# A change to a kernel

A Trainium2 kernel in raw Bass. Each change is traced through the code before it is run; then its result is given, and at the end why.

## The inputs

From the reference program:

~~~python
kernel_name = 'mk_flamingo_gated_d1_seqx_r4_f1eb8e'
~~~

The reference program's inputs, by name, type and shape:

~~~text
x: float32 [4, 1024, 256]
ctx_1024: float32 [4, 77, 256]
mask_Bx1xSxS2_if1: int32 [4, 1, 1024, 77]
g_xattn: float32 [1]
g_ffn: float32 [1]
L0_xattn_w_q: float32 [256, 256]
L0_xattn_b_q: float32 [256]
L0_xattn_w_k: float32 [256, 256]
L0_xattn_b_k: float32 [256]
L0_xattn_w_v: float32 [256, 256]
L0_xattn_b_v: float32 [256]
L0_xattn_w_o: float32 [256, 256]
L0_xattn_b_o: float32 [256]
L0_ffn_gate_w: float32 [4, 256]
L0_ffn_eg: float32 [4, 688, 256]
L0_ffn_eu: float32 [4, 688, 256]
L0_ffn_ed: float32 [4, 256, 688]
L0_ffn_sg: float32 [688, 256]
L0_ffn_su: float32 [688, 256]
L0_ffn_sd: float32 [256, 688]
~~~

## The kernel

This version passes the check below. Parts that the changes do not touch are left out, as marked.

~~~python
import concourse.bass as bass
from concourse import mybir
from contextlib import ExitStack
fp32 = mybir.dt.float32
f32r = mybir.dt.float32r
i32 = mybir.dt.int32
u8 = mybir.dt.uint8
ALU = mybir.AluOpType
ACT = mybir.ActivationFunctionType
AX = mybir.AxisListType
P = 128
B, S, H = 4, 1024, 256
SK = 77
NH, DH = 16, 16
N = B * S
NT = N // P
UT = 2
NU = NT // UT
# ... lines 19 to 24 left out
E = 4
EPS = 1e-5
TOPK = 2
FF = 688
FC = -(-FF // P)
# ... lines 30 to 37 left out
NE = N * TOPK // P
EG = 8
NSP = NS + 1
LAST_UP = (FC - 1) * P + LO_AT
SGU = LAST_UP + FT
FIRST = 4
LATE = (NU + 2 - FIRST) // 2
# ... lines 45 to 57 left out
        self.nc, self.at, self.end = nc, at, end
    def sb(self, name, shape, dt=fp32):
        size = 4
        for n in shape[1:]:
            size *= n
        size = -(-size // 32) * 32
        assert self.at + size <= self.end, (name, self.at, size, self.end)
        t = self.nc.alloc_sbuf_tensor_at(name, shape, dt, offset=self.at)
        self.at += size
        return t
# ... lines 68 to 102 left out
def routed(nc, v, sem, place, banks):
# ... lines 104 to 106 left out
    sb = Home(nc, *place["ring"]).sb
# ... lines 108 to 112 left out
    sb = Home(nc, *place["rows"]).sb
    hid = sb("hid", [P, FC * P])
# ... lines 115 to 118 left out
    (s_xT, s_xhi, s_xlo, s_gu, s_sil, s_hid, s_hT, s_hhi, s_hlo, s_y, s_yo, s_pad,
     s_get_at, s_add_at, s_add) = (sem("f" + n) for n in names)
    s_gat = [sem(f"fs_gat{k}") for k in range(2)]
    s_dup = sem("fs_dup")
    s_turn = sem("fs_turn")
# ... lines 124 to 131 left out
    def wait(eng, s, val):
        if isinstance(val, int) and val <= 0:
            return
        eng.wait_ge(s, val)
    def settle(eng):
        eng.sem_inc(s_turn, 1)
# ... lines 138 to 146 left out
    def on_gpsimd(pool, s_rows_out):
        gather = gathers(pool)
        def add(j, k):
# ... lines 150 to 155 left out
            pool.indirect_dma_start(out, bass.IndirectOffsetOnAxis(add_at[k][:, :], 0),
                                    yout[k][:, :], None, compute_op=ALU.add).then_inc(s_add, 16)
# ... lines 158 to 173 left out
    def x_high(act):
        def x_hi(j):
            act.wait_ge(s_xT, j + 1)
            wait(act, s_gu, j)
            act.activation(fxT[0][:, :, :], p_x[:, 0:KC * P].rearrange("p (c t) -> p c t", t=P),
                           ACT.Copy).then_inc(s_xhi, 1)
        return x_hi
    def on_scalar(act):
        x_hi = x_high(act)
        def step(j, k):
# ... lines 184 to 191 left out
            act.activation(hT[0][:, 4:FC, :], p_h[1][:, 0:2 * P].rearrange("p (c t) -> p c t", t=P),
                           ACT.Copy).then_inc(s_hhi, 1)
# ... lines 194 to 200 left out
    def on_vector(dve):
        x_lo = x_low(dve)
        nc.vector.memset(hid[:, FF:FC * P], 0.0).then_inc(s_pad, 1)
        def result(j, k):
            dve.wait_ge(s_y, j + 1)
            wait(dve, s_add, 16 * (j - 1))
            nc.vector.tensor_scalar(yout[k][:, :], p_y[:, 0:H], slots[:, bass.ds(j, 1)], None,
                                    ALU.mult).then_inc(s_yo, 1)
        def step(j, k):
# ... lines 210 to 212 left out
            nc.vector.tensor_tensor(hid[:, 0:FF], p_gu[:, FF:2 * FF], sil[:, :], ALU.mult).then_inc(s_hid, 1)
            nc.vector.tensor_tensor(hid[:, (FC - 1) * P + LO_AT:(FC - 1) * P + LO_AT + FT],
                                    p_gu[:, 2 * FF - FT:2 * FF], sil[:, FF - FT:FF], ALU.mult).then_inc(s_dup, 1)
# ... lines 216 to 235 left out
    def on_tensor(pe):
# ... lines 237 to 247 left out
        def down(j, e):
# ... lines 249 to 257 left out
            last.then_inc(s_y, 1)
        def hidden_T(j):
            pe.wait_ge(s_hid, j + 1)
# ... lines 261 to 288 left out
def attend_share_route(nc, v):
# ... lines 290 to 297 left out
    with st:
        def ps(name, shape, dt=fp32):
            return st.enter_context(nc.psum_tensor(name, shape, dt))
        def sem(name):
            return st.enter_context(nc.semaphore(name))
# ... lines 303 to 307 left out
        sb = Home(nc, AT[0], AT[0] + 3 * GU1).sb
# ... lines 309 to 312 left out
        sb = Home(nc, AT[1], AT[1] + 3 * GU1).sb
# ... lines 314 to 316 left out
        sb = Home(nc, AT[2], AT[2] + 3 * WD1).sb
# ... lines 318 to 320 left out
        sb = Home(nc, AT[3], AT[3] + 2 * WD1).sb
# ... lines 322 to 326 left out
        sb = Home(nc, AT[3] + 2 * WD1, AT[3] + 3 * WD1).sb
        xn = sb("xn", [P, 2, UT, H])
        oT = sb("oT", [P, KC, UT * P])
        at_row, at_val = [], []
        for k in range(2):
            sb = Home(nc, AT[k] + 2 * GU1, AT[k] + 3 * GU1).sb
            at_row.append(sb(f"at_row{k}", [P, EG, P], f32r))
            at_val.append(sb(f"at_val{k}", [P, EG, 3, NSP], f32r))
        sb = Home(nc, AT[2] + 2 * WD1, AT[2] + 3 * WD1).sb
# ... lines 336 to 343 stand in the diff
        pro = Home(nc, rest.at, rest.at + 6144)
        hT = [sb("shT_hi", [P, FC, UT * P], f32r)]
        ctxT = pro.sb("ctxT", [P, KC, B * SK])
        wk = pro.sb("wk", [P, KC, H])
        pro = Home(nc, rest.at, rest.at + 5120)
# ... lines 349 to 352 left out
        pro = Home(nc, rest.at, rest.at + 4096)
        yout = sb("syout", [P, 2, UT, H])
        zeros = pro.sb("zeros", [P, H])
        rows_at_home = rest.at
# ... lines 357 to 384 left out
        sb = over.sb
# ... lines 386 to 391 left out
        pr = sb("pr", [P, NT, E])
        left = sb("left", [P, NT, E])
        eq = sb("eq", [P, NT, E])
        pick = [sb(f"pick{k}", [P, NT, E]) for k in range(TOPK)]
# ... lines 396 to 398 left out
        taken, top1, top2, den, one_row = (sb(n, [P, NT]) for n in ("taken", "top1", "top2", "den", "one_row"))
# ... lines 400 to 404 left out
        w_parts = [sb(f"w_{s}", [P, NE], f32r) for s in ("hi", "lo")]
        tile_at, te, hit = (sb(n, [1, NS]) for n in ("tile_at", "te", "hit"))
        spare = sb("spare", [P, NS])
        p_s = ps("p_s", [P, 4, 512])
        p_t = ps("p_t", [P, 512])
        p_m = ps("p_m", [P, 512])
        p_f = [ps(f"p_f{k}", [P, 512]) for k in range(2)]
        s_ctx, s_wk, s_wv, s_wq, s_wo, s_gw, s_bias, s_tgb, s_init = (sem(n) for n in (
            "s_ctx", "s_wk", "s_wv", "s_wq", "s_wo", "s_gw", "s_bias", "s_tgb", "s_init"))
        s_x = [sem(f"s_x{k}") for k in range(XR)]
        s_x1st = [sem(f"s_x1st{k}") for k in range(XR)]
        s_mask = [sem(f"s_mask{k}") for k in range(2)]
        s_sraw = {k: sem(f"s_sraw_{k}") for k in "gud"}
        s_raw = [sem(f"s_raw{k}") for k in range(2)]
        s_xnst, s_xtst, s_xin, s_x1in, s_out, s_vblk = ([sem(f"{n}{k}") for k in range(2)] for n in (
            "s_xnst", "s_xtst", "s_xin", "s_x1in", "s_out", "s_vblk"))
        (s_id, s_own, s_zero, s_vzero, s_wpad, s_tail, s_const, s_ctxps, s_ctxT, s_gwps, s_gwT, s_kps, s_kT,
         s_khi, s_klo, s_vps, s_vall, s_kbhi, s_kblo, s_kbnext, s_tg, s_tgh, s_bog, s_z) = (sem(n) for n in (
             "s_id s_own s_zero s_vzero s_wpad s_tail s_const s_ctxps s_ctxT s_gwps s_gwT s_kps s_kT "
             "s_khi s_klo s_vps s_vall s_kbhi s_kblo s_kbnext s_tg s_tgh s_bog s_z").split())
        (s_bst1, s_mv1, s_ve1, s_pw1, s_rs1, s_xh, s_xb, s_xT, s_xTc, s_q, s_qhi, s_qlo, s_blind, s_S, s_cp, s_max,
         s_exp, s_rec, s_P, s_T, s_Tc, s_PV, s_oT, s_Wo, s_x1, s_bst2, s_mv2, s_ve2, s_pw2, s_rs2, s_xn, s_xnT,
         s_xnc, s_xnhi, s_xnlo, s_lg, s_lgc, s_F, s_th, s_ah, s_hid, s_hhi, s_hlo, s_hlast, s_D, s_y, s_wtr, s_whi,
         s_wlo) = (sem("m" + n) for n in (
             "s_bst1 s_mv1 s_ve1 s_pw1 s_rs1 s_xh s_xb s_xT s_xTc s_q s_qhi s_qlo s_blind s_S s_cp s_max "
             "s_exp s_rec s_P s_T s_Tc s_PV s_oT s_Wo s_x1 s_bst2 s_mv2 s_ve2 s_pw2 s_rs2 s_xn s_xnT "
             "s_xnc s_xnhi s_xnlo s_lg s_lgc s_F s_th s_ah s_hid s_hhi s_hlo s_hlast s_D s_y s_wtr s_whi "
             "s_wlo").split())
        s_turn = sem("s_turn_dve")
# ... lines 434 to 439 stand in the diff
                      (p_s[:, 0:GUB, :].rearrange("p b n -> p (b n)"), p_m, p_f, p_t))
        block = st.enter_context(nc.Block())
# ... lines 442 to 445 left out
        PER = sum(len(groups[m]) for m in "gud")
        PIECES = NE // EG
        def has(n):
            return 0 <= n < NU
        def wait(eng, s, val):
            if val > 0:
# ... lines 452 to 461 stand in the diff
            n = (i - FIRST) // 2
            if (i - FIRST) % 2:
# ... lines 464 to 476 left out
        def w_pieces(w, k, j, c0, cn, bank):
            whole = min(cn, FC - 1 - c0) * P
            if c0 + cn < FC:
                yield w[:, k, j * SGU + c0 * P:j * SGU + c0 * P + whole], bank[:, 0:whole]
            elif j == 0:
                yield w[:, k, c0 * P:FF], bank[:, 0:FF - c0 * P]
            else:
                yield w[:, k, SGU + c0 * P:SGU + c0 * P + whole], bank[:, 0:whole]
                yield w[:, k, LAST_UP:LAST_UP + FT], bank[:, whole:whole + FT]
        def e_group(G):
            e, r = divmod(G, PER)
# ... lines 488 to 490 left out
        def matrix_of(G):
            e, r = divmod(G, PER)
            return 3 * e + (r // len(GU) if r < 2 * len(GU) else 2)
        def groups_before(q):
            return q // 3 * PER + q % 3 * len(GU)
        def raw_count(q):
# ... lines 497 to 503 stand in the diff
            o = 0 if kind == "g" else FF
# ... lines 505 to 526 stand in the diff
        AFTER_UNIT = {q: unit_of(groups_before(q - 1) - 1) for q in range(2, 3 * E)}
        TAILS_AT = [AFTER[PER * e + PER - 1] - 2 for e in range(E - 1)]
        def columns(g):
            return slice(g * EG, (g + 1) * EG)
        @block.sync
        def _(sp):
# ... lines 533 to 562 left out
            def load_x1(n):
                sp.wait_ge(s_x1st[n % XR], 16 * (n // XR + 1))
                wait(sp, s_y, n - 1)
                sp.dma_start(x1in[:, n % 2, :, :].rearrange("p t h -> p (t h)"), x1_d[n]).then_inc(s_x1in[n % 2], 16)
            def store_y(n):
                sp.wait_ge(s_y, n + 1)
                sp.dma_start(o_u[:, n, :, :], yout[:, n % 2, :, :]).then_inc(s_out[n % 2], 16)
            def expert_matrix(q):
                if q < 2:
                    sp.wait_ge(s_wtr, PER)
# ... lines 573 to 600 left out
            def step(i):
# ... lines 602 to 606 left out
                odd = (i - FIRST) % 2
# ... lines 608 to 648 left out
        def _(pool):
            def rstd(n, k, s_mv, s_ve, s_pw, s_rs, s_used):
# ... lines 651 to 653 left out
                pool.tensor_tensor(rs[k][:, par, :], mv[k][:, par, :, 1], epst[:, :], ALU.add).then_inc(s_ve, 1)
                pool.tensor_tensor(nb[k][:, par, :], mv[k][:, par, :, 0], minus[:, :], ALU.mult).then_inc(s_ve, 1)
# ... lines 656 to 658 left out
                pool.tensor_tensor(nb[k][:, par, :], nb[k][:, par, :], rs[k][:, par, :], ALU.mult).then_inc(s_rs, 1)
# ... lines 660 to 663 left out
            def residual_bias(n):
# ... lines 665 to 668 left out
                pool.tensor_tensor(u, u, bog[:, :].unsqueeze(1).broadcast_to([P, UT, H]), ALU.add).then_inc(s_xb, 1)
            def normalise(n, j):
# ... lines 671 to 673 left out
                pool.tensor_tensor(pr_, pr_, rinv[:, t, m * HH:(m + 1) * HH].unsqueeze(2).broadcast_to([P, HH, SK]),
                                   ALU.mult).then_inc(s_P, 1)
            def key_block(b, s, m, done):
                return pool.tensor_tensor(
                    kblk[s][:, b % 2, m * HW:(m + 1) * HW].rearrange("p (h k) -> p h k", h=HH),
                    kTs[s][:, m, b * SK:(b + 1) * SK].unsqueeze(1).broadcast_to([P, HH, SK]),
                    own[:, :].unsqueeze(2).broadcast_to([P, HH, SK]), ALU.mult).then_inc(done, 1)
            def xn_lo(n):
                pool.wait_ge(s_xnhi, n + 1)
                pool.wait_ge(s_xin[n % 2], 16 * (n // 2 + 1))
                wait(pool, s_F, FC * (n - 1))
                pool.tensor_tensor(xns[1][:, n % 2, :, :], xin[:, n % 2, :, :], xns[0][:, n % 2, :, :],
                                   ALU.subtract).then_inc(s_xnlo, 1)
            def h_lo(n, c):
                pool.wait_ge(s_hhi, FC * n + c + 1)
                wait(pool, s_D, n)
                pool.tensor_tensor(hT[1][:, c, :], hid[:, c, :], hT[0][:, c, :], ALU.subtract).then_inc(s_hlo, 1)
# ... lines 691 to 724 left out
            def tails(e):
                q = 3 * e + 2
                pool.wait_ge(s_raw[q % 2], raw_count(q))
                if e == 0:
                    pool.wait_ge(s_wtr, PER)
                else:
                    pool.wait_ge(s_etr, PER * e)
# ... lines 732 to 753 left out
            def step(i):
                n = (i - FIRST) // 2
                odd = (i - FIRST) % 2
# ... lines 757 to 764 left out
                if i >= FIRST and odd:
# ... lines 766 to 769 left out
                if i >= FIRST and odd:
# ... lines 771 to 773 left out
                if i % UB in (1, 2) and i // UB + 1 < B:
                    b = i // UB + 1
                    wait(pool, s_S, 4 * UB * (b - 1))
                    for m in range(KC):
# ... lines 778 to 787 stand in the diff
            for i in range(NU + 2):
                step(i)
            route_consts()
            id_cols = ids[:, :, :].rearrange("p k t -> p (k t)")
            def values(g):
                shape = [P, EG, NSP]
                pool.wait_ge(s_til, g + 1)
                if g >= 2:
                    pool.wait_ge(s_spread, g - 1)
                pool.wait_ge(s_iota, 6)
                pool.tensor_tensor(at_val[g % 2][:, :, 0, :], at_til[g % 2][:, :, :],
                                   id_cols[:, columns(g)].unsqueeze(2).broadcast_to(shape), ALU.mult).then_inc(s_vid, 1)
                pool.tensor_tensor(at_val[g % 2][:, :, 2, :], at_til[g % 2][:, :, :],
# ... lines 801 to 809 stand in the diff
                if k == TABLE + 1:
                    pool.wait_ge(s_table, 4)
                    for par in range(2):
# ... lines 813 to 817 left out
            for n in range(LATE, NU):
                k = 7 * (n - LATE)
# ... lines 820 to 825 left out
                if has(n + 1):
                    xn_lo(n + 1)
# ... lines 828 to 836 left out
        def _(act):
# ... lines 838 to 854 left out
            def xT_copy(n):
                act.wait_ge(s_xT, n + 1)
                wait(act, s_q, n)
                act.activation(xT[:, :, :], cols(p_m[:, :]), ACT.Copy).then_inc(s_xTc, 1)
# ... lines 859 to 865 left out
            def exps(n, j, h0, h1):
# ... lines 867 to 871 left out
                for h in range(h0, h1):
                    hd = m * HH + h
                    col = (h % 4) * SK
# ... lines 875 to 877 left out
                if h1 == HH:
                    last.then_inc(s_exp, 1)
            def t_copy(n, g):
                act.wait_ge(s_T, 5 * n + g + 1)
                wait(act, s_PV, n)
                act.activation(pT[:, 2 * g:2 * g + 2, :], cols(p_t[:, :]), ACT.Copy).then_inc(s_Tc, 1)
            def o_copy(n):
                act.wait_ge(s_PV, n + 1)
                wait(act, s_Wo, n)
                act.activation(oT[:, :, :], cols(p_m[:, :]), ACT.Copy).then_inc(s_oT, 1)
            def xn_copy(n):
# ... lines 889 to 891 left out
                act.activation(xnT[:, n % 2, :, :], cols(p_m[:, :]), ACT.Copy).then_inc(s_xnc, 1)
            def lg_copy(n):
                act.wait_ge(s_lg, n + 1)
                act.activation(lg[:, UT * n:UT * (n + 1), :], p_m[:, 0:UT * E].rearrange("p (t e) -> p t e", t=UT),
                               ACT.Copy).then_inc(s_lgc, 1)
            def xn_hi(n):
                act.wait_ge(s_xin[n % 2], 16 * (n // 2 + 1))
                wait(act, s_F, FC * (n - 1))
# ... lines 900 to 908 stand in the diff
                if n == 0:
                    act.wait_ge(s_wpad, 4)
                r = P if c < FC - 1 else FT
                act.activation(hT[0][0:r, c, :], hid[0:r, c, :], ACT.Copy).then_inc(s_hhi, 1)
            def w_hi(w):
                kind, k, c0, cn = w_group(w)
                act.wait_ge(s_wtr, w + 1)
                bank = p_f[w % 2]
                if kind == "d":
                    last = act.activation(swd[0][:, c0:c0 + cn, :], bank[:, :].rearrange("p (c h) -> p c h", h=H),
                                          ACT.Copy)
                else:
                    for dst, src in w_pieces(swgu[0], k, "gu".index(kind), c0, cn, bank):
                        last = act.activation(dst, src, ACT.Copy)
                last.then_inc(s_whi, 1)
            def e_hi(G):
# ... lines 925 to 929 left out
                if G == 2 * PER:
                    act.wait_ge(s_spread, PIECES)
# ... lines 932 to 939 left out
                act.activation(dst, src, ACT.Copy).then_inc(s_ehi, 1)
# ... lines 941 to 948 left out
            act.activation(kTs[0][:, :, :], kT[:, :, :], ACT.Copy).then_inc(s_khi, 1)
# ... lines 950 to 953 left out
            act.activation(tgx[:, :], tgx[:, :], ACT.Tanh).then_inc(s_tg, 1)
            act.activation(tgf[:, :], tgf[:, :], ACT.Tanh).then_inc(s_tg, 1)
            act.wait_ge(s_gwps, 1)
            act.activation(gwT[:, :, :], p_t[:, 0:KC * E].rearrange("p (c e) -> p c e", e=E), ACT.Copy).then_inc(s_gwT, 1)
            normed(1)
            def step(i):
                n = (i - FIRST) // 2
                odd = (i - FIRST) % 2
# ... lines 962 to 980 left out
                if f and odd:
# ... lines 982 to 985 left out
                if f and odd:
# ... lines 987 to 994 left out
                    exps(i, 1, HH // 2, HH)
                for w in weights_in(i)[2:4]:
# ... lines 997 to 1002 stand in the diff
                    xn_copy(i - 2)
                if has(i - 1):
# ... lines 1005 to 1013 left out
                if f and odd:
                    h_hi(n, 3)
                    gate(n, 5)
# ... lines 1017 to 1023 stand in the diff
                if f and odd:
                    h_hi(n, 5)
                if has(i) and not odd:
                    exps(i, 3, HH // 2, HH)
                if has(i + 2) and not odd:
                    normed(i + 2)
            for i in range(NU + 2):
                step(i)
# ... lines 1032 to 1042 stand in the diff
                extra(k)
                gate(n, 1)
                extra(k + 1)
# ... lines 1046 to 1049 left out
                if has(n + 1):
                    xn_hi(n + 1)
# ... lines 1052 to 1068 left out
        def _(dve):
            def settle():
                dve.sem_inc(s_turn, 1)
# ... lines 1072 to 1085 left out
            def attended(n):
# ... lines 1087 to 1089 left out
                nc.vector.scalar_tensor_tensor(out=slot, in0=cols(p_m[:, :]), scalar=tgx[:, :], in1=slot,
                                               op0=ALU.mult, op1=ALU.add).then_inc(s_x1, 1)
# ... lines 1092 to 1108 left out
            def half_max(n, j):
                t, m = j % 2, j // 2
                dve.wait_ge(s_S, 4 * n + j + 1)
                wait(dve, s_exp, 4 * (n - 1) + j + 1)
                dve.wait_ge(s_blind, n + 1)
                settle()
                sc = p_s[:, 2 * t:2 * t + 2, 0:4 * SK].rearrange("p n (h k) -> p n h k", k=SK)
                shape = [P, 2, 4, SK]
                nc.vector.copy_predicated(
                    sc, blind[:, n % 2, t, :].unsqueeze(1).unsqueeze(1).broadcast_to(shape),
                    hidden[:, :].unsqueeze(2).unsqueeze(3).broadcast_to(shape)).then_inc(s_cp, 1)
# ... lines 1120 to 1122 left out
            def recip(n, j):
                t, m = j % 2, j // 2
                dve.wait_ge(s_exp, 4 * n + j + 1)
                wait(dve, s_P, 4 * (n - 1) + j + 1)
                nc.vector.reciprocal(rinv[:, t, m * HH:(m + 1) * HH], rowsum[:, t, m * HH:(m + 1) * HH]).then_inc(s_rec, 1)
            def inner(n, c):
                bank = f_bank(n, c)
                if c < FC - 1:
                    r, up = P, bank[:, UT * P:2 * UT * P]
# ... lines 1132 to 1143 stand in the diff
                                        hT[0][0:FT, FC - 1, :], ALU.subtract).then_inc(s_hlast, 1)
            def result(n):
                dve.wait_ge(s_D, n + 1)
# ... lines 1147 to 1150 left out
                nc.vector.scalar_tensor_tensor(out=yout[:, n % 2, :, :], in0=cols(d_bank(n)[:, :]),
                                               scalar=tgfh[:, :], in1=x1in[:, n % 2, :, :], op0=ALU.mult,
                                               op1=ALU.add).then_inc(s_y, 1)
            def w_lo(w):
                kind, k, c0, cn = w_group(w)
                dve.wait_ge(s_whi, w + 1)
                bank = p_f[w % 2]
                if kind == "d":
                    last = nc.vector.tensor_tensor(swd[1][:, c0:c0 + cn, :], bank[:, :].rearrange("p (c h) -> p c h", h=H),
                                                   swd[0][:, c0:c0 + cn, :], ALU.subtract)
                else:
                    j = "gu".index(kind)
                    for (dst, src), (hi, _) in zip(w_pieces(swgu[1], k, j, c0, cn, bank),
# ... lines 1164 to 1166 left out
            def e_lo(G):
                dve.wait_ge(s_ehi, G + 1)
                dst, src = e_part(G, 1)
                nc.vector.tensor_tensor(dst, src, e_part(G, 0)[0], ALU.subtract).then_inc(s_elo, 1)
            def key_hi(m):
                nc.vector.tensor_tensor(
                    kblk[0][:, 0, m * HW:(m + 1) * HW].rearrange("p (h k) -> p h k", h=HH),
                    kTs[0][:, m, 0:SK].unsqueeze(1).broadcast_to([P, HH, SK]),
                    own[:, :].unsqueeze(2).broadcast_to([P, HH, SK]), ALU.mult).then_inc(s_kbhi, 1)
# ... lines 1176 to 1181 left out
            for k in range(KC):
                dve.wait_ge(s_ctxps, k + 1)
                nc.vector.tensor_copy(ctxT[:, k, :], p_s[:, k, 0:B * SK]).then_inc(s_ctxT, 1)
            stats_1(0)
            dve.wait_ge(s_bias, 48)
            for m in range(KC):
                dve.wait_ge(s_kps, m + 1)
                nc.vector.tensor_scalar(kT[:, m, :], p_s[:, 2 + m, 0:B * SK], bk[:, m:m + 1], DH ** -0.5,
                                        ALU.add, ALU.mult).then_inc(s_kT, 1)
# ... lines 1191 to 1198 left out
            for k in range(2):
                dve.wait_ge(s_vps, k + 1)
                nc.vector.tensor_tensor(vall[:, 2 * k:2 * k + 2, :], cols(p_f[k][0:SK, :]),
                                        bv[:, :].unsqueeze(1).broadcast_to([SK, 2, H]), ALU.add).then_inc(s_vall, 1)
            stats_1(1)
            dve.wait_ge(s_tg, 2)
            nc.vector.tensor_scalar(bog[:, :], bog[:, :], tgx[:, :], None, ALU.mult).then_inc(s_bog, 1)
            nc.vector.tensor_scalar(tgfh[:, :], tgf[:, :], 0.5, None, ALU.mult).then_inc(s_tgh, 1)
            dve.wait_ge(s_tgh, 1)
            def step(i):
                n = (i - FIRST) // 2
                odd = (i - FIRST) % 2
# ... lines 1211 to 1263 left out
            tt, ts = nc.vector.tensor_tensor, nc.vector.tensor_scalar
            wide = [P, NT, E]
            def equal_to(dst, values, top):
                link(tt(eq[:, :, :], values, top[:, :].unsqueeze(2).broadcast_to(wide), ALU.is_equal))
                link(nc.vector.tensor_copy(dst[:, :, 0], eq[:, :, 0]))
                link(nc.vector.tensor_copy(taken[:, :], eq[:, :, 0]))
            def first_of(dst):
                for e in range(1, E):
                    link(tt(dst[:, :, e], eq[:, :, e], taken[:, :], ALU.is_gt))
                    link(tt(taken[:, :], taken[:, :], eq[:, :, e], ALU.max))
            def below_top():
                dve.wait_ge(s_lgc, NU)
                dve.wait_ge(s_xn, NU)
                for k in range(XR):
                    dve.wait_ge(s_x1st[k], 16 * len(range(k, NU, XR)))
                link(nc.vector.tensor_reduce(top1[:, :], lg[:, :, :], AX.X, ALU.max))
                tt(ex[:, :, :], lg[:, :, :], top1[:, :].unsqueeze(2).broadcast_to(wide), ALU.subtract).then_inc(s_p, 1)
            def probabilities():
                dve.wait_ge(s_ex, 1)
                link(nc.vector.tensor_reduce(den[:, :], pr[:, :, :], AX.X, ALU.add))
                link(nc.vector.reciprocal(den[:, :], den[:, :]))
                link(tt(pr[:, :, :], pr[:, :, :], den[:, :].unsqueeze(2).broadcast_to(wide), ALU.mult))
                link(nc.vector.tensor_reduce(top1[:, :], pr[:, :, :], AX.X, ALU.max))
            def without_first():
                link(ts(left[:, :, :], pick[0][:, :, :], -2.0, None, ALU.mult))
                link(tt(left[:, :, :], left[:, :, :], pr[:, :, :], ALU.add))
                link(nc.vector.tensor_reduce(top2[:, :], left[:, :, :], AX.X, ALU.max))
            def chosen():
                link(tt(sel[:, :, :], pick[0][:, :, :], pick[1][:, :, :], ALU.add))
                link(nc.vector.memset(one_row[:, :], 1.0))
            def ranks():
                for e in range(E):
                    link(nc.vector.tensor_tensor_scan(cum[:, e, :], one_row[:, :], sel[:, :, e], 0.0,
                                                      ALU.mult, ALU.add))
                nc.vector.tensor_copy(total[:, :], cum[:, :, NT - 1]).then_inc(s_tot, 1)
            def shares():
                link(tt(den[:, :], top1[:, :], top2[:, :], ALU.add))
                link(ts(den[:, :], den[:, :], 1e-20, None, ALU.add))
                link(nc.vector.reciprocal(den[:, :], den[:, :]))
                link(ts(den[:, :], den[:, :], tgf[:, :], None, ALU.mult))
            def weights():
                link(tt(weight[:, 0, :], top1[:, :], den[:, :], ALU.mult))
                link(tt(weight[:, 1, :], top2[:, :], den[:, :], ALU.mult))
# ... lines 1307 to 1312 stand in the diff
                link(ts(count[:, :], p_t[:, E:2 * E], float(P - 1), None, ALU.add))
                link(nc.vector.tensor_copy(padded_i[:, :], count[:, :]))
                link(ts(padded_i[:, :], padded_i[:, :], P.bit_length() - 1, P.bit_length() - 1,
                        ALU.arith_shift_right, ALU.logical_shift_left))
                link(nc.vector.tensor_copy(padded[:, :], padded_i[:, :]))
            def starts():
                link(nc.vector.memset(start[:, 0:1], 0.0))
                for e in range(1, E):
                    link(tt(start[:, e:e + 1], start[:, e - 1:e], padded[:, e - 1:e], ALU.add))
                link(tt(base[:, :], base[:, :], start[:, :], ALU.add))
                link(ts(base[:, :], base[:, :], -1.0, None, ALU.add))
            def numbered():
                link(tt(cum[:, :, :], cum[:, :, :], base[:, :].unsqueeze(2).broadcast_to([P, E, NT]), ALU.add))
            def position(k):
                link(tt(ttmp[:, :, :], pick[k][:, :, :], cum[:, :, :].rearrange("p e t -> p t e"), ALU.mult))
                link(nc.vector.tensor_reduce(posf[:, k * NT:(k + 1) * NT], ttmp[:, :, :], AX.X, ALU.add))
            def tiles_and_rows():
                link(nc.vector.tensor_copy(pos_i[:, :], posf[:, :]))
                link(ts(til_i[:, :], pos_i[:, :], P.bit_length() - 1, None, ALU.arith_shift_right))
                link(ts(row_i[:, :], pos_i[:, :], P - 1, None, ALU.bitwise_and))
                link(nc.vector.tensor_copy(til_f[:, :], til_i[:, :]))
                link(nc.vector.tensor_copy(row_f[:, :], row_i[:, :]))
            def experts_of_tiles():
                dve.wait_ge(s_iota, 6)
                link(nc.vector.tensor_copy(tile_at[:, :], tile_at_i[:, :]))
                link(ts(te[:, :], tile_at[:, :], start[0:1, 1:2], None, ALU.is_ge))
                for e in range(2, E):
                    link(ts(hit[:, :], tile_at[:, :], start[0:1, e:e + 1], None, ALU.is_ge))
                    link(tt(te[:, :], te[:, :], hit[:, :], ALU.add))
                link(nc.vector.tensor_copy(expert_of[:, :], te[:, :]))
            hot = [P, EG, NSP]
# ... lines 1344 to 1349 stand in the diff
                    for k in range(2):
                        dve.wait_ge(s_xtst[k], 16 * (NU // 2))
                tt(at_til[g % 2][:, :, :], iota_til[:, :].unsqueeze(1).broadcast_to(hot),
                   til_f[:, columns(g)].unsqueeze(2).broadcast_to(hot), ALU.is_equal).then_inc(s_til, 1)
# ... lines 1354 to 1363 stand in the diff
                nc.vector.tensor_copy(slots[:, :], p_m[:, NSP:NSP + NS]).then_inc(s_table, 1)
                dve.wait_ge(s_table, 2)
                nc.vector.scalar_tensor_tensor(out=slot_id[:, :], in0=p_m[:, 0:NS], scalar=float(N), in1=spare[:, :],
# ... lines 1367 to 1419 stand in the diff
                last_lo(n - 1)
                extra(k)
                inner(n, 1)
# ... lines 1423 to 1434 left out
            for G in range(LAST3, LAST3 + 2 * len(GU)):
# ... lines 1436 to 1438 left out
            for G in range(LAST3 + 2 * len(GU), PER * E):
# ... lines 1440 to 1442 left out
        def _(pe):
# ... lines 1444 to 1459 left out
            def scores(n, j):
                t, m = j % 2, j // 2
                b = n // UB
                wait(pe, s_exp, 4 * n + j - 1)
# ... lines 1464 to 1524 left out
            def gate_up(n, c):
                if c == 0:
                    pe.wait_ge(s_xnlo, n + 1)
# ... lines 1528 to 1534 stand in the diff
                    pe.wait_ge(s_hid, FC * n + 2)
                elif c == 1:
                    wait(pe, s_hid, FC * n)
                else:
                    pe.wait_ge(s_hid, FC * n + c - (c != 2))
                bank = f_bank(n, c)
                for j in range(2 if c < FC - 1 else 1):
                    for k in range(KC):
                        for q, (w, x) in enumerate(PASSES):
                            last = nc.tensor.matmul(bank[:, j * UT * P:(j + 1) * UT * P],
                                                    swgu[w][:, k, j * SGU + c * P:j * SGU + (c + 1) * P],
                                                    xns[x][:, n % 2, k, :],
                                                    start=(k == 0 and q == 0), stop=(k == KC - 1 and q == 2))
                last.then_inc(s_F, 1)
# ... lines 1549 to 1555 stand in the diff
                    for c in range(FC - 1):
                        for q, (x, w) in enumerate(PASSES):
                            nc.tensor.matmul(bank[:, t * H:(t + 1) * H], hT[x][:, c, at], swd[w][:, c, :],
                                             start=(c == 0 and q == 0), stop=False)
                    for w in range(2):
                        last = nc.tensor.matmul(bank[:, t * H:(t + 1) * H], hT[0][:, FC - 1, at], swd[w][:, FC - 1, :],
                                                start=False, stop=(w == 1))
                last.then_inc(s_D, 1)
            def w_T(w):
# ... lines 1565 to 1569 left out
                bank = p_f[w % 2]
                src_raw = raw["gud".index(kind) % 2]
                pe.wait_ge(s_sraw[kind], 16 if kind == "d" else 32)
                if kind == "d":
                    if c0 + cn == FC:
                        pe.wait_ge(s_tail, 2)
                    for c in range(c0, c0 + cn):
                        for kk in range(KC):
                            src = tail[:, kk, :] if c == FC - 1 else src_raw[:, kk * FF + c * P:kk * FF + (c + 1) * P]
                            last = nc.tensor.transpose(bank[:, (c - c0) * H + kk * P:(c - c0) * H + (kk + 1) * P],
                                                       src, ident[:, :])
                else:
                    for c in range(c0, c0 + cn):
                        r = P if c < FC - 1 else FT
                        last = nc.tensor.transpose(bank[:, (c - c0) * P:(c - c0) * P + r],
                                                   src_raw[0:r, c * H + k * P:c * H + (k + 1) * P], ident[0:r, 0:r])
                last.then_inc(s_wtr, 1)
# ... lines 1587 to 1597 stand in the diff
                    if kind == "d":
                        if c == FC - 1:
                            pe.wait_ge(s_tail, 2 * e + 4)
                        for kk in range(KC):
                            src = tail[:, kk, :] if c == FC - 1 else raw[q % 2][:, kk * FF + c * P:kk * FF + (c + 1) * P]
                            last = nc.tensor.transpose(bank[:, (c - c0) * H + kk * P:(c - c0) * H + (kk + 1) * P],
                                                       src, ident[:, :])
                    else:
                        last = nc.tensor.transpose(bank[:, (c - c0) * P:(c - c0) * P + r],
# ... lines 1607 to 1610 left out
            for k in range(KC):
                for b in range(B):
                    last = nc.tensor.transpose(p_s[:, k, b * SK:(b + 1) * SK], ctx_sb[:, b, k * P:(k + 1) * P],
# ... lines 1614 to 1687 left out
            def bases():
# ... lines 1689 to 1691 left out
                nc.tensor.matmul(p_t[:, 0:E], below[:, :], total[:, :], start=True, stop=True)
                nc.tensor.matmul(p_t[:, E:2 * E], ones[:, :], total[:, :], start=True, stop=True).then_inc(s_base, 1)
            def spread(g):
                pe.wait_ge(s_row, g + 1)
                pe.wait_ge(s_val, g + 1)
                pe.wait_ge(s_vid, g + 1)
                pe.wait_ge(s_vlo, g + 1)
                if g == 0:
                    pe.wait_ge(s_lgc, NU)
                for c in range(EG):
                    last = nc.tensor.matmul(p_m[:, 0:3 * NSP], at_row[g % 2][:, c, :],
                                            at_val[g % 2][:, c, :, :].rearrange("p k j -> p (k j)"),
                                            start=(g == 0 and c == 0), stop=(g == PIECES - 1 and c == EG - 1))
                last.then_inc(s_spread, 1)
# ... lines 1706 to 1716 stand in the diff
                extra(k)
                gate_up(n, 1)
                extra(k + 1)
# ... lines 1720 to 1729 left out
            for G in range(LAST3, LAST3 + 3):
                e_T(G)
            down(NU - 1)
            for G in range(LAST3 + 3, PER * E):
                e_T(G)
                if G == LAST3 + 2 * len(GU) - 1:
                    pe.wait_ge(s_table, 4)
                    late["rows_T"](pe)(0, 0)
            pe.wait_ge(s_elo, PER * E)
            pe.wait_ge(s_y, NU)
# ... lines 1740 to 1758 left out
~~~

## The check

Each version is built for the chip and then run in the instruction-level simulator with its race detector on. The run must end, and the outputs must be finite and agree with the reference within bounds. A version can fail by a data race, a semaphore race, a deadlock, NaN or inf, wrong values, a read of memory that it has not written, or a refusal by the build. The simulator fills memory that was never written with NaN and refuses most reads of bytes that still belong to an earlier tile.

## Change 1, to the kernel above

~~~diff
--- before.py
+++ after.py
@@ -336,8 +336,7 @@
         at_til = [sb(f"at_til{k}", [P, EG, NSP]) for k in range(2)]
         sb = rest.sb
         lg = sb("lg", [P, NT, E])
-        th = sb("th", [P, 2, UT * P])
-        ah = sb("ah", [P, 2, UT * P])
+        th = sb("th", [P, 4, UT * P])
         pro = Home(nc, rest.at, rest.at + 6144)
         hid = sb("shid", [P, FC, UT * P])
         ctx_sb = pro.sb("ctx_sb", [SK, B, H])
@@ -434,6 +433,7 @@
         s_etr, s_ehi, s_elo = sem("s_etr"), sem("s_ehi"), sem("s_elo")
         s_consts, s_iota, s_pool, s_p, s_ex, s_tot, s_base, s_route = (sem(n) for n in (
             "s_consts", "s_iota", "s_pool_chain", "s_p", "s_ex", "s_tot", "s_base", "s_route"))
+        s_weights = sem("s_weights")
         s_spread, s_row, s_til, s_val, s_vid, s_vlo, s_table = (sem(n) for n in (
             "s_spread", "s_row", "s_til", "s_val", "s_vid", "s_vlo", "s_table"))
         late = routed(nc, v, sem, {"ring": ring, "rows": (rows_at_home, rows_at_home + 16384)},
@@ -452,10 +452,15 @@
                 eng.wait_ge(s, val)
         def cols(ap, n=UT):
             return ap.rearrange("p (c t) -> p c t", c=n)
+        wide_f = [p_f[0], p_s[:, 2, :], p_s[:, 3, :], p_f[1]]
+        def bank_at(use, n):
+            return wide_f[use % 4] if n >= LATE else p_f[use % 2]
         def f_bank(n, c):
-            return p_f[(7 * n + c + (c >= 2)) % 2]
+            return bank_at(7 * n + c + (c >= 2), n)
         def d_bank(n):
-            return p_f[(7 * (n + 1) + 2) % 2]
+            return bank_at(7 * (n + 1) + 2, n + 1)
+        def e_bank(G):
+            return (p_s[:, 0, :], p_s[:, 1, :], p_t)[(G - LAST3) % 3 if G >= LAST3 else G % 2]
         def fill(i):
             if not FIRST <= i < NU + 2:
                 return {}
@@ -497,7 +502,7 @@
             return sum((16 if i % 3 == 2 else 32) for i in range(q + 1) if i % 2 == q % 2)
         def e_part(G, s):
             e, kind, k, c0, cn = e_group(G)
-            bank = p_s[:, G % 4, :]
+            bank = e_bank(G)
             if kind == "d":
                 return (ewd[s][:, e * FC + c0:e * FC + c0 + cn, :],
                         bank[:, 0:cn * H].rearrange("p (c h) -> p c h", h=H))
@@ -505,22 +510,14 @@
             w = min((c0 + cn) * P, FF) - c0 * P
             return ewgu[s][:, e * KC + k, o + c0 * P:o + c0 * P + w], bank[:, 0:w]
         LAST3 = PER * (E - 1)
-        ONE_HOT = 25
-        TABLE = ONE_HOT + 4 * PIECES + 2
+        W_UNIT = {7: (5,), 8: (0, 3, 6), 9: (0, 3, 6), 10: (0, 3, 4, 6), 11: (0, 1, 3, 6), 12: (0, 1, 3, 6), 13: (0, 1, 3),
+                  14: (4, 5, 6), 15: (0, 1, 1, 1, 3, 4, 4, 5)}
+        HOT_AT = [7 * (n - LATE) + m for n, m in ((10, 1), (11, 1), (11, 4), (12, 1), (12, 4), (13, 1), (13, 4), (14, 1))]
+        SPREAD_AT = [7 * (n - LATE) + m for n, m in ((10, 4), (11, 4), (12, 0), (12, 4), (13, 0), (13, 4), (14, 0), (14, 3))]
+        TABLE = 7 * (14 - LATE) + 4
+        GROUP_AT = [7 * (n - LATE) + m for n in sorted(W_UNIT) for m in W_UNIT[n]]
         def groups_after(k):
-            early = {2: (0, 1), 5: (1, 3), 9: (3, 5), 12: (5, 6), 15: (6, 8), 18: (8, 9), 21: (9, 11)}
-            if k in early:
-                return range(*early[k])
-            g, r = divmod(k - ONE_HOT, 4)
-            if 0 <= g < PIECES:
-                at = PER + g + min(g, 3)
-                if r == 0 and g < 3:
-                    return range(at, at + 1)
-                if r == 3:
-                    return range(at + (g < 3), at + (g < 3) + 1)
-                return range(0)
-            k -= ONE_HOT + 4 * PIECES + 1
-            return range(2 * PER + 2 * k, 2 * PER + (2 * k + 2 if k < 4 else PER)) if 0 <= k < 5 else range(0)
+            return [G for G, at in enumerate(GROUP_AT) if at == k]
         AFTER = {G: k for k in range(7 * (NU - LATE)) for G in groups_after(k)}
         def unit_of(G):
             return LATE + AFTER[G] // 7 if G in AFTER else NU
@@ -778,10 +775,12 @@
                         key_block(b, i % UB - 1, m, s_kbnext)
                 if has(i):
                     normalise(i, 2)
+                if i == NU + 1:
+                    xn_lo(n + 1)
                 if i >= FIRST and odd:
                     h_lo(n, 3)
                     h_lo(n, 4)
-                if i >= FIRST - 1 and odd:
+                if i >= FIRST - 1 and odd and i <= NU:
                     xn_lo(n + 1)
                 if has(i):
                     normalise(i, 3)
@@ -801,9 +800,8 @@
                                    w_parts[1][:, columns(g)].unsqueeze(2).broadcast_to(shape),
                                    ALU.mult).then_inc(s_vlo, 1)
             def extra(k):
-                g, r = divmod(k - ONE_HOT, 4)
-                if 0 <= g < PIECES and r == 1:
-                    values(g)
+                if k in HOT_AT:
+                    values(HOT_AT.index(k))
                 for e in range(E - 1):
                     if TAILS_AT[e] == k:
                         tails(e)
@@ -900,9 +898,10 @@
                 act.activation(xns[0][:, n % 2, :, :], xin[:, n % 2, :, :], ACT.Copy).then_inc(s_xnhi, 1)
             def gate(n, c):
                 act.wait_ge(s_F, FC * n + c + 1)
-                wait(act, s_hid, FC * n + c - 1)
+                wait(act, s_hid, FC * n + c - 3)
                 r = P if c < FC - 1 else FT
-                act.activation(th[0:r, c % 2, :], f_bank(n, c)[0:r, 0:UT * P], ACT.Tanh, scale=0.5).then_inc(s_th, 1)
+                act.activation(th[0:r, (FC * n + c) % 4, :], f_bank(n, c)[0:r, 0:UT * P], ACT.Tanh,
+                               scale=0.5).then_inc(s_th, 1)
             def h_hi(n, c):
                 act.wait_ge(s_hid, FC * n + c + 1)
                 wait(act, s_D, n)
@@ -997,6 +996,8 @@
                     w_hi(w)
                 if f and odd:
                     h_hi(n, 2)
+                if i == NU + 1:
+                    xn_hi(n + 1)
                 if f:
                     gate(n, 4 if odd else 1)
                 if has(i - 2):
@@ -1017,7 +1018,7 @@
                     h_hi(n, 4)
                 for w in weights_in(i)[4:]:
                     w_hi(w)
-                if i >= FIRST - 1 and odd:
+                if i >= FIRST - 1 and odd and i <= NU:
                     xn_hi(n + 1)
                 if has(i):
                     exps(i, 3, 0, HH // 2)
@@ -1032,11 +1033,24 @@
             def weigh():
                 act.wait_ge(s_p, 1)
                 act.activation(pr[:, :, :], ex[:, :, :], ACT.Exp).then_inc(s_ex, 1)
+            def shares_at(g):
+                act.wait_ge(s_til, g + 1)
+                if g == 0:
+                    act.wait_ge(s_weights, 1)
+                if g >= 2:
+                    act.wait_ge(s_spread, g - 1)
+                for c in range(EG):
+                    col = g * EG + c
+                    last = act.activation(at_val[g % 2][:, c, 1, :], at_til[g % 2][:, c, :], ACT.Copy,
+                                          scale=w_parts[0][:, col:col + 1].bitcast(fp32))
+                last.then_inc(s_val, 1)
             def extra(k):
                 if k == 0:
                     weigh()
                 for G in groups_after(k):
                     e_hi(G)
+                if k in HOT_AT:
+                    shares_at(HOT_AT.index(k))
             for n in range(LATE, NU):
                 k = 7 * (n - LATE)
                 gate(n, 0)
@@ -1132,12 +1146,13 @@
                 else:
                     r, up = FT, bank[LO_AT:LO_AT + FT, 0:UT * P]
                 dve.wait_ge(s_th, FC * n + c + 1)
-                nc.vector.scalar_tensor_tensor(out=ah[0:r, c % 2, :], in0=th[0:r, c % 2, :], scalar=1.0,
-                                               in1=bank[0:r, 0:UT * P], op0=ALU.add, op1=ALU.mult).then_inc(s_ah, 1)
+                half_gate = th[0:r, (FC * n + c) % 4, :]
+                nc.vector.scalar_tensor_tensor(out=half_gate, in0=half_gate, scalar=1.0, in1=bank[0:r, 0:UT * P],
+                                               op0=ALU.add, op1=ALU.mult).then_inc(s_ah, 1)
                 dve.wait_ge(s_ah, FC * n + c + 1)
                 if c < FC - 1:
                     wait(dve, s_hlo, (FC - 1) * (n - 1) + c + 1)
-                nc.vector.tensor_tensor(hid[0:r, c, :], up, ah[0:r, c % 2, :], ALU.mult).then_inc(s_hid, 1)
+                nc.vector.tensor_tensor(hid[0:r, c, :], up, half_gate, ALU.mult).then_inc(s_hid, 1)
             def last_lo(n):
                 dve.wait_ge(s_hhi, FC * (n + 1))
                 nc.vector.tensor_tensor(hT[0][LO_AT:LO_AT + FT, FC - 1, :], hid[0:FT, FC - 1, :],
@@ -1307,6 +1322,7 @@
                 w_cols = weight[:, :, :].rearrange("p k t -> p (k t)")
                 link(nc.vector.tensor_copy(w_parts[0][:, :], w_cols))
                 link(tt(w_parts[1][:, :], w_cols, w_parts[0][:, :], ALU.subtract))
+                dve.sem_inc(s_weights, 1)
             def counts():
                 dve.wait_ge(s_base, 1)
                 link(nc.vector.tensor_copy(base[:, :], p_t[:, 0:E]))
@@ -1344,6 +1360,7 @@
             def places(g):
                 if g >= 2:
                     dve.wait_ge(s_spread, g - 1)
+                    dve.wait_ge(s_val, g - 1)
                     dve.wait_ge(s_vid, g - 1)
                     dve.wait_ge(s_vlo, g - 1)
                 if g == 0:
@@ -1354,10 +1371,6 @@
             def rows_at(g):
                 tt(at_row[g % 2][:, :, :], iota_row[:, :].unsqueeze(1).broadcast_to([P, EG, P]),
                    row_f[:, columns(g)].unsqueeze(2).broadcast_to([P, EG, P]), ALU.is_equal).then_inc(s_row, 1)
-            def shares_at(g):
-                dve.wait_ge(s_til, g + 1)
-                tt(at_val[g % 2][:, :, 1, :], at_til[g % 2][:, :, :],
-                   w_parts[0][:, columns(g)].unsqueeze(2).broadcast_to(hot), ALU.mult).then_inc(s_val, 1)
             def table():
                 dve.wait_ge(s_spread, PIECES)
                 ts(spare[:, :], p_m[:, 0:NS], 0.0, row_at[:, :], ALU.is_equal, ALU.mult).then_inc(s_table, 1)
@@ -1367,53 +1380,46 @@
                                                op0=ALU.add, op1=ALU.add).then_inc(s_table, 1)
                 tt(slots[:, :], p_m[:, 2 * NSP:2 * NSP + NS], slots[:, :], ALU.add).then_inc(s_table, 1)
             def extra(k):
+                n, m = LATE + k // 7, k % 7
+                if (n, m) == (7, 0):
+                    below_top()
+                if (n, m) == (7, 1):
+                    probabilities()
+                    equal_to(pick[0], pr[:, :, :], top1)
+                if (n, m) == (7, 3):
+                    first_of(pick[0])
+                if (n, m) == (7, 4):
+                    without_first()
+                if (n, m) == (7, 6):
+                    equal_to(pick[1], left[:, :, :], top2)
+                if (n, m) == (8, 1):
+                    first_of(pick[1])
+                    chosen()
+                    ranks()
+                if (n, m) == (8, 4):
+                    shares()
+                if (n, m) == (8, 5):
+                    weights()
+                if (n, m) == (9, 1):
+                    counts()
+                    starts()
+                if (n, m) == (9, 4):
+                    numbered()
+                    position(0)
+                if (n, m) == (9, 5):
+                    position(1)
+                if (n, m) == (10, 1):
+                    tiles_and_rows()
+                if (n, m) == (14, 1):
+                    experts_of_tiles()
+                if k in HOT_AT:
+                    g = HOT_AT.index(k)
+                    places(g)
+                    rows_at(g)
+                if k == TABLE:
+                    table()
                 for G in groups_after(k):
                     e_lo(G)
-                if k == 0:
-                    below_top()
-                if k == 1:
-                    probabilities()
-                if k == 3:
-                    equal_to(pick[0], pr[:, :, :], top1)
-                if k == 4:
-                    first_of(pick[0])
-                if k == 6:
-                    without_first()
-                if k == 7:
-                    equal_to(pick[1], left[:, :, :], top2)
-                if k == 8:
-                    first_of(pick[1])
-                if k == 10:
-                    chosen()
-                if k == 11:
-                    ranks()
-                if k == 13:
-                    shares()
-                if k == 14:
-                    weights()
-                if k == 16:
-                    counts()
-                if k == 17:
-                    starts()
-                if k == 19:
-                    numbered()
-                    position(0)
-                if k == 20:
-                    position(1)
-                if k == 22:
-                    tiles_and_rows()
-                if k == 24:
-                    experts_of_tiles()
-                g, r = divmod(k - ONE_HOT, 4)
-                if 0 <= g < PIECES:
-                    if r == 0:
-                        places(g)
-                    if r == 1:
-                        rows_at(g)
-                    if r == 2:
-                        shares_at(g)
-                if k == TABLE:
-                    table()
             for n in range(LATE, NU):
                 k = 7 * (n - LATE)
                 inner(n, 0)
@@ -1528,7 +1534,14 @@
                     if n == 0:
                         pe.wait_ge(s_wlo, PER)
                         pe.wait_ge(s_wpad, 4)
-                if c == 0:
+                if n >= LATE:
+                    if n == LATE and c == 0:
+                        pe.wait_ge(s_exp, 4 * NU)
+                    if c < FC - 1:
+                        pe.wait_ge(s_hid, FC * n + c - (3 if c < 2 else 2))
+                    else:
+                        pe.wait_ge(s_y, n)
+                elif c == 0:
                     wait(pe, s_hid, FC * (n - 1) + 5)
                 elif c == 3:
                     wait(pe, s_y, n)
@@ -1549,7 +1562,12 @@
             def down(n):
                 pe.wait_ge(s_hlo, (FC - 1) * (n + 1))
                 pe.wait_ge(s_hlast, n + 1)
-                pe.wait_ge(s_hid, min(FC * (n + 1) + 1, FC * NU))
+                if n < LATE - 1:
+                    pe.wait_ge(s_hid, FC * (n + 1) + 1)
+                elif n < NU - 1:
+                    pe.wait_ge(s_hid, FC * (n + 1) - 1)
+                else:
+                    pe.wait_ge(s_hid, FC * NU)
                 bank = d_bank(n)
                 for t in range(UT):
                     at = slice(t * P, (t + 1) * P)
@@ -1587,11 +1605,13 @@
             def e_T(G):
                 e, kind, k, c0, cn = e_group(G)
                 q = matrix_of(G)
-                if G < 4:
+                if G < 2:
                     pe.wait_ge(s_exp, 4 * NU)
+                elif G < LAST3:
+                    pe.wait_ge(s_elo, G - 1)
                 else:
-                    pe.wait_ge(s_elo, G - 3)
-                bank = p_s[:, G % 4, :]
+                    pe.wait_ge(s_elo, max(G - 2, LAST3))
+                bank = e_bank(G)
                 pe.wait_ge(s_raw[q % 2], raw_count(q))
                 for c in range(c0, c0 + cn):
                     r = min(P, FF - c * P)
@@ -1706,11 +1726,10 @@
             def extra(k):
                 for G in groups_after(k):
                     e_T(G)
-                if k == 13:
+                if k == 7 * (8 - LATE) + 3:
                     bases()
-                g, r = divmod(k - ONE_HOT, 4)
-                if 0 < g <= PIECES and r == 0:
-                    spread(g - 1)
+                if k in SPREAD_AT:
+                    spread(SPREAD_AT.index(k))
             for n in range(LATE, NU):
                 k = 7 * (n - LATE)
                 gate_up(n, 0)
~~~

### Trace

**Step 1. Hunks in order.**
- `th` grows to 4 slots and `ah` goes.
- `s_weights` is new.
- `wide_f`, `bank_at` and `e_bank` remap PSUM. Units n >= LATE rotate over p_f0, p_s2, p_s3, p_f1; expert groups use p_s0/p_s1, then p_s0/p_s1/p_t.
- `W_UNIT`, `HOT_AT`, `SPREAD_AT`, `TABLE` and `GROUP_AT` replace the schedule.
- Pool: `xn_lo(n+1)` moves earlier at i == NU+1, and `values` follows `HOT_AT`.
- ACT: `gate` waits and slots change, `xn_hi` moves, and `shares_at` arrives.
- DVE: `inner` works in place, `s_weights` is incremented, `places` waits on `s_val`, `shares_at` leaves, and `extra` is rescheduled.
- PE: new waits in `gate_up`, `down` and `e_T`; new spots for `bases` and `spread`.

**Step 2. Constants.** N=4096, NT=32, NU=16, LATE=(16+2-4)//2=7, FC=6, NE=64, PIECES=8. FC=6 is cut into chunks of 4 and 2 for KC=2, so GU has 4 groups; d has 3; PER=11, LAST3=33. `W_UNIT` holds 1+3+3+4+4+4+3+3+8=33 entries, so G=0..32 each get one place. `HOT_AT` and `SPREAD_AT` hold 8 each. `TABLE`=53, that is (14,4). The counts agree.

**Step 3. Bank rotation.** Does every `gate_up` wait cover the use four back? Uses in unit n are 7n (c0), 7n+1 (c1), 7n+2 (down n-1), 7n+3..7n+6 (c2..c5).
- c0: the previous use is c2 of n-1, so s_hid 6n-3 is needed. `c - (3 if c < 2 else 2)` gives 6n-3.
- c1: previous c3, needs 6n-2, gets 6n-2.
- down(n-1): previous c4, needs 6n-1; `FC * (n + 1) - 1` gives it.
- c2: previous c5 of n-1, needs 6n, gets 6n.
- c3 and c4: previous c0 and c1, need 6n+1 and 6n+2, get them.
- c5: previous down(n-1), needs result(n-1); `pe.wait_ge(s_y, n)` gives it.

s_hid comes from the second DVE operation, the last reader of the bank, and the ACT tanh precedes it through s_th.

**Step 4. Changeover at unit 7.** Use 49 goes to p_s2 and 50 to p_s3, last read by attention; `pe.wait_ge(s_exp, 4 * NU)` frees them. down(6), use 51, takes p_f1, last held by c4 of unit 6 (47%2=1), needing s_hid 41. n=6 is not below LATE-1, so the wait is 41. c2 takes p_f0, last held by c5 of unit 6, needing 42, and waits for 42. down(5) still uses the old banks and the old wait 37. The last, down(15), has use 114, bank p_s3, held before by c4 of unit 15 (use 110): it needs 95 and waits 96.

**Step 5. Expert banks.** For G<33 the bank is G%2, and G-2 must be read: s_elo >= G-1, as written. G=33 takes p_s0 (previous G=32, needs 33); G=34 takes p_s1 (previous 31); G=35 takes p_t, last read in `counts`, which precedes e_lo(32) in DVE order. G=36 needs e_lo(33), s_elo 34 = G-2. The late phase uses p_s and p_t after `s_elo, PER * E` and `s_y, NU`; `rows_T` follows `s_table` 4. Banks p_s0/1 and p_s2/3 are distinct, and the Trainium skill's PSUM page puts collisions per bank and quadrant, so expert copies beside unit matmuls do not collide.

**Step 6. th in place.** Slot (6n+c)%4 was last read by product 6n+c-4; `wait(act, s_hid, FC * n + c - 3)` is that count. The first DVE operation overwrites its own in0 elementwise, the s_ah wait follows, and the product reads it. Bytes: 4 slots against 2+2, so later offsets stay put.

**Step 7. shares_at on ACT.** Who writes w_parts[0]? DVE `weights` at (8,5), through `link`. The body of `link` is left out. `below_top` reads top1 directly after `link(...)`, so link must wait after its operation, and `dve.sem_inc(s_weights, 1)` then follows completion. The s_til wait orders it again, since places(0) at (10,1) is later on DVE. A [P,1] scale is a legal per-partition pointer on ScalarE; at_til is 0 or 1, so the product is exactly the f32r value. Eight activations with one increment on the last rest on ACT's strict FIFO, as in `w_hi`.

Reuse: at_val of g-2 is released by s_spread >= g-1. at_til is now also read by ACT, and `dve.wait_ge(s_val, g - 1)` covers that. Expert 2 lies over at_val; `act.wait_ge(s_spread, PIECES)` at G=22, place (14,4), follows spread(7) at (14,3).

**Step 8. Can the new schedule cycle?**
- hot2 (11,4) needs spread(0) at (10,4); hot3 (12,1) spread(1) at (11,4); hot4 (12,4) spread(2) at (12,0); hot5 (13,1) spread(3) at (12,4); hot6 (13,4) spread(4) at (13,0); hot7 (14,1) spread(5) at (13,4). Each is earlier.
- Each spread follows its hot place: (10,1)→(10,4), (11,1)→(11,4), (11,4)→(12,0), ..., (14,1)→(14,3).
- table (14,4) follows spread(7), and pool at 54 follows table.
- ranks (8,1), bases (8,3), counts (9,1) are in order, as are weigh and below_top at (7,0).

ACT now waits on DVE at the same place. For m=1, ACT has done `gate(n, 1)` before `extra(k + 1)`, so DVE's inner(n,1) can finish. For m=4 the ACT calls are left out, so that place is not shown.

**Step 9. Three groups at (15,1).** G=26,27,28 on two banks: e_T(28) waits s_elo 27, that is e_lo(26), issued at the same place by DVE after ACT's e_hi(26). It drains.

**Step 10. Raw loads.** `AFTER_UNIT`: q2→8, q3 and q4→10, q5→11, q6→12, q7→13, q8..q10→15. First uses: q2 at (10,3), q3 at (11,0), q4 at (12,0), q5 at (13,0), q6 at (14,4), q7 at (15,1), q8 at (15,4). Each comes after its load's unit or after the groups it waits for. The sync loop's order within a unit is left out. Tails fall at (10,4), (13,1), (15,3), before their last d group.

**Step 11. xn moved.** At i=17, n=6: xn_hi(7) and xn_lo(7) each run once, since `i <= NU` drops the later call. They wait s_F 36, units 0..5, and slot 1 was last used by unit 5. ACT's xn_hi(7) sits after h_hi(6,2), which needs nothing from pool's step 17 beyond that point, so no cycle appears. The load of xin(7) is unseen.

**Step 12. Weighing.** Every rotated bank, slot and piece has a wait of at least the count needed. The riskiest new access is unit 7 onward writing p_s2/p_s3, closed by `pe.wait_ge(s_exp, 4 * NU)` and the s_hid counts of step 3; next is ACT's same-place wait on DVE. What remains is an order hidden in left-out lines, where a deadlock would be the likeliest failure. The forecast is that the version passes.

Verdict before the run: it passes the check (chance of passing: 80 in 100).

### Result

The version passed the check.

## Why change 1 passed

A near version failed with a data race:

~~~text
PsumBankConflict: PSUM bank conflict (core 0): PE WRITE(p_s) and the earlier DVE READ(p_s) both use PSUM bank 3, partitions 0-31, and nothing orders them: the earlier instruction is DVE instruction #520 and engine PE is only synchronized with DVE instructions through #516.
Prior Instruction I-5209 : DVE TensorTensor wait:S[ms_hlo]>=32 out=[dt.float32@shid_93_set+256:[[1536, 128], [1, 256]]] in=[dt.float32@p_s_set+1792:[[2048, 128], [1, 256]], dt.float32@th_92_set+768:[[1024, 128], [1, 256]]] op=AluOpType.mult  update:S[ms_hid]++1
[cut]
~~~

From that version to this one:

~~~diff
--- before.py
+++ after.py
@@ -1538,6 +1538,7 @@
                     if n == LATE and c == 0:
                         pe.wait_ge(s_exp, 4 * NU)
-                    pe.wait_ge(s_hid, FC * n + c - 3)
-                    if c == FC - 1:
+                    if c < FC - 1:
+                        pe.wait_ge(s_hid, FC * n + c - (3 if c < 2 else 2))
+                    else:
                         pe.wait_ge(s_y, n)
                 elif c == 0:
~~~

The likeliest break was the four-bank rotation `wide_f[use % 4]`: each `gate_up` must wait for the last DVE read of the use four back. Since use is `7 * n + c + (c >= 2)`, `down` takes one of the seven uses in a unit. For c0 and c1 the step back crosses three chunks' worth of s_hid, for c2 to c4 only two. `FC * n + c - (3 if c < 2 else 2)` follows that.

The near version used `FC * n + c - 3` for every c. Its message fits n=7, c=1: the s_hlo wait is 5*6+2=32, the th offset 768 is slot (42+1)%4=3, and p_s+1792 is the second half of bank 3. That product is s_hid count 44. Bank 3 is use 50, next taken by use 54, `gate_up(7, 4)`. The near wait was 42+4-3=43, one short; this version waits 44. The message names a PE write without its instruction, so `gate_up(7, 4)` is likely, by arithmetic.

The deciding rule, that TensorE and VectorE must be ordered on one bank and quadrant, is in both the message and the Trainium skill's PSUM page. The race detector's pass covers the simulator; a chip was not run.

The trace in hindsight. Step 3 decided it: its c4 count, 6n+2, is the one that the reported race fits; the near version's own s_hid waits for c2 and c3 were one below the step's counts, 6n and 6n+1, as well, but the printed message does not report those. Recounts of steps 2, 4, 5, 6 and 8 to 11 agree, among them 33 groups, use 114 on p_s3 and s_hid 41 for `down(6)`. Steps 7 (`link`), 8 (ACT's calls at m=4), 10 (the sync loop) and 11 (the load of xin) rested partly on left-out lines and said so; the pass settles those doubts for the simulator, including the deadlock held likeliest in step 12.

To carry over. When a PSUM rotation is widened and another user shares the ring, recompute for each chunk index which earlier use held the bank and the exact semaphore count of its last read; one constant offset need not fit all chunks.
